# A change to a kernel

A Trainium2 kernel in raw Bass for eight cores. Each change is traced through the code before it is run; then its result is given, and at the end why.

## The inputs

From the reference program:

~~~python
kernel_name = 'mk_macaron_d1_jaxref_r8_2299a0'
~~~

The reference program's inputs, by name, type and shape, before any split over the cores:

~~~text
L0_attn_x: float32 [4, 1024, 128]
L0_attn_Wq: float32 [128, 128]
L0_attn_bq: float32 [128]
L0_attn_Wk: float32 [128, 128]
L0_attn_bk: float32 [128]
L0_attn_Wv: float32 [128, 128]
L0_attn_bv: float32 [128]
L0_attn_Wo: float32 [128, 128]
L0_attn_bo: float32 [128]
L0_ffn_Wg: float32 [128, 8]
L0_ffn_bg: float32 [8]
L0_ffn_W1: float32 [8, 128, 512]
L0_ffn_b1: float32 [8, 512]
L0_ffn_W2: float32 [8, 512, 128]
L0_ffn_b2: float32 [8, 128]
~~~

## The kernel

This version passes the check below. Parts that the changes do not touch are left out, as marked.

~~~python
from contextlib import ExitStack
import numpy as np
import concourse.bass as bass
import concourse.mybir as mybir
F32 = mybir.dt.float32
F32R = mybir.dt.float32r
U32 = mybir.dt.uint32
ALU = mybir.AluOpType
ACT = mybir.ActivationFunctionType
AX = mybir.AxisListType
P = 128
D = 128
B, S = 4, 1024
CORES = 8
CORES_PER_SEQ = CORES // B
OWN = S // CORES_PER_SEQ
# ... lines 17 to 20 left out
HC = F // P
CH = 512
CT = CH // P
# ... lines 24 to 31 left out
BUSY = {("turn_xn",): 3, ("max", 0, 3): 2, ("max", 0, 4): 3, ("max", 0, 5): 3, ("place", 0): 4}
# ... lines 33 to 35 left out
UNIT = 2
LAG = 2
H, DH = 16, 8
HG = 4
G = H // HG
SLOT = P // HG
ROWS = SLOT // DH
PARTS = ROWS - 1
SUM_ROW = 1
KT = S // P
QT = OWN // P
HALF = 512
PAIR = 2
RING = 7
QUERY, KEY, QUERY_SWAPPED, KEY_SWAPPED, VALUE = range(5)
MATS = 5
ATT_LOADS = 6 + G
# ... lines 53 to 57 left out
def wait(eng, sem, n):
    if n > 0:
        eng.wait_ge(sem, n)
def three_pass(pe, out, lhs, rhs, start, stop, passes=range(3)):
    pairs = ((0, 0), (1, 0), (0, 1))
    for n in passes:
        a, b = pairs[n]
        ins = pe.matmul(out, lhs[a], rhs[b], start=start and n == 0, stop=stop and n == len(pairs) - 1)
    return ins
# ... lines 67 to 69 left out
    def sb(self, name, shape, dt=F32):
        return self.ctx.enter_context(self.nc.sbuf_tensor(f"{self.tag}_{name}", shape, dt))
    def psum(self, name, shape):
        return self.ctx.enter_context(self.nc.psum_tensor(f"{self.tag}_{name}", shape, F32))
    def sem(self, name):
        return self.ctx.enter_context(self.nc.semaphore(f"{self.tag}_{name}"))
class Kept:
    def __init__(self, nc, ctx):
        k = Scope(nc, ctx, "kept")
        self.x_all = k.sb("x_all", [P, TILES * D])
# ... lines 80 to 94 left out
        self.raw = [self.region[:, 0:OWN], self.region[:, OWN:OWN + S]]
        self.xn_others = self.region[:, 3 * F:4 * F]
        self.att_w_raw = self.region[:, (W_RING // 2) * 2 * F:][:, 0:MATS * D].rearrange("p (m d) -> p m d", m=MATS)
        self.att_w = [k.sb(f"att_w_{p}", [P, MATS, D], F32R) for p in ("hi", "lo")]
        self.wo = k.sb("wo", [P, G, D])
        self.b_qk = k.sb("b_qk", [P, MATS])
        self.b_v = k.sb("b_v", [P, 1])
        self.wo_flat = k.sb("wo_flat", [P, D])
        self.b_o = k.sb("b_o", [P, D])
        self.rope = k.sb("rope", [P, 2, S])
        self.xn = k.sb("xn", [P, QT, D])
        self.att_stats = k.sb("att_stats", [P, QT, 6])
        self.att_mean_var = k.sb("att_mean_var", [P, QT, 2])
        self.att_var_eps = k.sb("att_var_eps", [P, QT])
        self.att_rstd = k.sb("att_rstd", [P, QT])
        self.high = [k.sb("high_q", [P, OWN], F32R), k.sb("high_k", [P, S], F32R)]
        self.low = [k.sb("low_q", [P, OWN], F32R), k.sb("low_k", [P, S], F32R)]
        self.first_query = k.sb("first_query", [P, OWN], F32R)
        self.spread = k.sb("spread", [P, ROWS + HG * (P + SLOT)], F32R)
        self.max_rows = k.sb("max_rows", [P, HG])
        self.neg_max_part = k.sb("neg_max_part", [P, 2, QT, HG])
# ... lines 116 to 131 left out
def part(h):
    return slice(h * OWN, (h + 1) * OWN)
def att_statistics(dve, kept, h):
    base = 2 * QT * h
    for t in range(QT):
        at = slice(h * OWN + t * P, h * OWN + (t + 1) * P)
        dve.bn_stats(kept.att_stats[:, t, :], kept.x_all[:, at]).then_inc(kept.ln_step, 1)
    dve.wait_ge(kept.ln_step, base + QT)
    for t in range(QT):
        dve.bn_aggr(kept.att_mean_var[:, t, :], kept.att_stats[:, t, :]).then_inc(kept.ln_step, 1)
    dve.wait_ge(kept.ln_step, base + 2 * QT)
# ... lines 143 to 146 left out
def att_normalise(dve, kept, h):
    dve.wait_ge(kept.rstd_ready, h + 1)
    for t in range(QT):
        at = slice(h * OWN + t * P, h * OWN + (t + 1) * P)
# ... lines 151 to 156 left out
def rotate(dve, kept, m, h, made, swapped, filled, read):
    a, b = kept.xn[:, :, :].rearrange("p t d -> p (t d)"), kept.raw[m][:, part(h)]
    high = kept.high[m][:, part(h)]
    for table, (out, bank, w) in enumerate(((a, made, m), (b, swapped, m + 2))):
        dve.wait_ge(*filled[table])
        dve.scalar_tensor_tensor(out, bank, kept.b_qk[:, w:w + 1], kept.rope[:, table, part(h)],
                                 ALU.add, ALU.mult).then_inc(read[table][0], 1)
    for sem, n in read:
# ... lines 165 to 175 left out
def fill_spread(pool, kept):
    pool.memset(kept.spread[:, :].bitcast(F32), 0.0).then_inc(kept.spread_filled, 1)
    pool.wait_ge(kept.spread_filled, 1)
    out = kept.spread[:, ROWS:].rearrange("p (j c) -> p j c", j=HG)[:, :, 0:SLOT:ROWS]
    pool.tensor_copy(out, kept.ident[:, 0:HG * DH].rearrange("p (j d) -> p j d", j=HG)).then_inc(kept.spread_filled, 1)
def spread(kept, j, r):
    return kept.spread[:, j * P + ROWS - r:(j + 1) * P + ROWS - r]
def place_queries(sp, kept, out, g, done):
    rows = slice(g * P // ROWS, (g + 1) * P // ROWS)
    for r, p in enumerate((kept.high, kept.high, kept.low)):
        sp.dma_start(out[r::ROWS, :].bitcast(F32), p[QUERY][rows, :].bitcast(F32)).then_inc(done, 16)
def place_keys(sp, kept, out, g, j, h, done, low_waited=None):
    rows = slice((g * HG + j) * DH, (g * HG + j + 1) * DH)
    for r, p in ((0, kept.high), (2, kept.high), (1, kept.low)):
        if p is kept.low and low_waited is not None:
            sp.wait_ge(*low_waited)
        sp.dma_start(out[j * SLOT + r:(j + 1) * SLOT:ROWS, j, :].bitcast(F32),
                     p[KEY][rows, part(h)].bitcast(F32)).then_inc(done, 16)
def ffn_phase(nc, tag, kept, n_tokens, ffn, first, c_dram, out_dram):
# ... lines 195 to 198 left out
    with ExitStack() as ctx:
        ph = Scope(nc, ctx, tag)
# ... lines 201 to 283 left out
        UNITS = HC // UNIT
# ... lines 285 to 296 left out
        def _(sp):
# ... lines 298 to 306 left out
            if first:
                sp.dma_start(x_all[:, 0:CH].rearrange("p (t d) -> p t d", d=D),
# ... lines 309 to 312 left out
                for e in range(E):
# ... lines 314 to 316 left out
                    sp.dma_start(w_raw[:, e % W_RING, F:2 * F].rearrange("p (c d) -> p c d", d=D),
# ... lines 318 to 321 left out
                    if e == 2:
                        sp.dma_start(x_all[:, CH:].rearrange("p (t d) -> p t d", d=D),
# ... lines 324 to 331 left out
                sp.dma_start(kept.wo_flat[:, :], ffn["Wo"]).then_inc(kept.att_loaded, 16)
                sp.dma_start(kept.b_o[:, :], ffn["b_o"].partition_broadcast(P)).then_inc(kept.att_loaded, 16)
                for g in range(G):
                    sp.dma_start(kept.wo[0::ROWS, g, :], ffn["Wo"][g * P // G:(g + 1) * P // G, :]).then_inc(kept.att_loaded, 16)
# ... lines 336 to 348 left out
            else:
# ... lines 350 to 353 left out
                sp.dma_start(out_dram.rearrange("(t p) d -> p t d", p=P),
                             x_all[:, tokens(0)].rearrange("p (t d) -> p t d", d=D)).then_inc(stored, 16)
                sp.wait_ge(stored, 16)
        @block.gpsimd
        def _(pool):
            if first:
                pool.memset(kept.wo[:, :, :], 0.0).then_inc(filled, 1)
# ... lines 361 to 381 left out
        def _(dve):
            steps = [0]
            def step(ins):
                ins.then_inc(dve_step, 1)
# ... lines 386 to 450 left out
            def hidden_low(i, n):
                dve.wait_ge(hi_ready, UNITS * i + (n + 1))
# ... lines 453 to 484 left out
            def body(k, first_chunk, last):
                for e in range(E):
# ... lines 487 to 505 left out
                    for n in range(UNITS):
# ... lines 507 to 515 left out
                    if first and last and e == 3:
                        att_normalise(dve, kept, 0)
                        dve.wait_ge(bias_filled, 1)
                        dve.tensor_tensor(kept.b_o[:, :], kept.b_o[:, :], g_bank[:, 0:D], ALU.add).then_inc(bias_added, 1)
# ... lines 520 to 531 left out
                    if first and first_chunk and e + SPLIT_AHEAD == E:
                        dve.tensor_copy(kept.own_keys, slot_rows(kept, OWN)).then_inc(kept.first_filled, 1)
                        last_rows = ident.rearrange("p (j d r) -> p j d r", j=HG, r=ROWS)[:, :, :, ROWS - 1]
# ... lines 535 to 559 left out
        def _(act):
# ... lines 561 to 571 left out
            def gelu(k, e, n):
                i = k * E + e
                if i >= H_RING:
                    act.wait_ge(lo_ready, UNITS * (i - H_RING) + n + 1)
# ... lines 576 to 597 left out
            def body(k, first_chunk, last):
                for e in range(E):
# ... lines 600 to 602 left out
                    for n in range(UNITS):
# ... lines 604 to 606 left out
                        if first and last and (e, n) == (4, UNITS - 1):
# ... lines 608 to 613 left out
                        if not last and (e, n) == (E - 1, UNITS - 1):
                            gate_out(k + 1, t_use("gate", k))
            bodies(body)
            for n in range(UNITS):
                hidden_high(LAST, n)
        @block.tensor
        def _(pe):
            def turn(n, ins_of):
                wait(pe, t_drained, n)
                for t in range(CT):
                    ins = ins_of(t)
                ins.then_inc(t_filled, 1)
# ... lines 626 to 634 left out
            def logits(k, n):
                pe.wait_ge(t_drained, n + 1)
                for t in range(CT):
                    ins = pe.matmul(g_ps[:, t, :], xn_whole[:, t * P:(t + 1) * P], kept.wg[:, :], start=False, stop=t == CT - 1)
                ins.then_inc(g_filled, 1)
# ... lines 640 to 660 left out
            def second_product(i):
                e = i % E
                wait(pe, y_scaled, i - 1)
                for c in range(HC):
                    if c % UNIT == 0:
                        pe.wait_ge(lo_ready, UNITS * i + c // UNIT + 1)
                    at = slice(F + c * P, F + (c + 1) * P)
                    ins = three_pass(pe, y_ps[:, i % 2, :], [w_hi[:, e, at], w_lo[:, e, at]],
                                     [h_hi[:, i % 2, c, :], h_lo[:, i % 2, c, :]], c == 0, c == HC - 1)
                ins.then_inc(w2_done, 1)
            if first:
                pe.wait_ge(filled, FILLED)
                keep_busy(pe, h_ps[:, 0, :], kept.wo[:, 0, :], kept.wo[:, :, :].rearrange("p t c -> p (t c)"), BUSY_FFN[0])
# ... lines 674 to 678 left out
            turn_xn(0, t_use("xn", -1))
            if first:
                pe.wait_ge(w_high_act, 1)
            keep_busy(pe, h_ps[:, 0, :], kept.w_hi[:, 0, 0:P], kept.w_hi[:, 0, 0:CH], BUSY_LOGITS)
            logits(0, t_use("xn", -1))
            keep_busy(pe, h_ps[:, 0, :], kept.w_hi[:, 0, 0:P], kept.w_hi[:, 0, 0:CH], 0 if first else BUSY_HIDDEN)
            if first:
                pe.wait_ge(b_ready, 1)
            pe.wait_ge(xhi_ready, 1)
            def body(k, first_chunk, last):
                for e in range(E):
                    i = k * E + e
                    if first and first_chunk:
                        pe.wait_ge(w_split, e + 1)
                    if not first_chunk and e == 0:
                        pe.wait_ge(xlo_ready, k + 1)
                    first_product(k, e)
                    if first_chunk and e == GATE_AT:
                        turn_gate(0, t_use("gate", -1))
                    if not last and e == E - 1:
                        turn_gate(k + 1, t_use("gate", k))
                    if not first_chunk and e == LAG:
                        turn_result(k - 1)
                    if first and last and e == 4:
                        pe.wait_ge(kept.xn_ready, QT)
                        turn(t_use("att_xn", NCH), lambda t: pe.transpose(t_ps[:, t * P:(t + 1) * P], kept.xn[:, t, :], ident))
                    if first and last and e == 2:
                        pe.wait_ge(kept.att_loaded, 16 * ATT_LOADS)
                        pe.wait_ge(logit_read, NCH)
                        pe.matmul(g_bank[:, 0:D], kept.b_v[:, :].to_broadcast([P, P]), kept.wo_flat[:, :], start=True,
                                  stop=True).then_inc(bias_filled, 1)
                    if first and last and e in (5, 6):
                        m, what = ((KEY, "att_key"), (QUERY, "att_query"))[e - 5]
                        pe.wait_ge(kept.att_w_split, 2)
                        pe.wait_ge(bias_added, 1)
                        pe.wait_ge(t_drained, t_use(what, NCH))
                        wait(pe, logit_read, NCH)
                        wait(pe, swapped_read, e - 5)
                        project(pe, kept, t_ps[:, :], m, 0).then_inc(t_filled, 1)
                        project(pe, kept, g_bank[:, :], m + 2, 0).then_inc(swapped_filled, 1)
                    if i >= LAG:
                        second_product(i - LAG)
                    if not last and e == 1:
                        turn_xn(k + 1, t_use("xn", k))
                    if not last and e == 3:
                        logit_bias(k + 1)
                        logits(k + 1, t_use("xn", k))
            def own_maximum(n):
                if n == 0:
                    pe.wait_ge(kept.query_placed[0], 16 * PARTS)
                    pe.wait_ge(gelu_done, HC * NCH * E)
                    pe.wait_ge(kept.own_placed[0], 16 * PARTS)
                for q in (2 * n, 2 * n + 1):
                    ins = pe.matmul(h_ps[:, q, :], kept.first_query[:, q * P:(q + 1) * P], kept.own_keys[:, 0, :],
                                    start=True, stop=True)
                ins.then_inc(own_max_filled, 1)
            bodies(body)
            second_product(LAST - 1)
            if first:
                for n in range(OWN_FIRST):
                    own_maximum(n)
            second_product(LAST)
            turn_result(NCH - 1)
def attention_phase(nc, tag, kept):
    x_all, ident = kept.x_all, kept.ident
    with ExitStack() as ctx:
        ph = Scope(nc, ctx, tag)
        BLOCKS = OWN // SLOT
        DEN_STEPS = 4
        SLOTS = (RING + 1) // 2
        query = [kept.first_query, ph.sb("query", [P, OWN], F32R)]
        query_max = ph.sb("query_max", [P, 2, OWN], F32R)
        key_more = ph.sb("key", [P, 4, HG, OWN], F32R)
        keys = [(kept.own_keys, key_more[:, 0]), (key_more[:, 1], key_more[:, 2]), (kept.xn_keys, key_more[:, 3])]
        value = ph.sb("value", [P, KT, H, SLOT])
        neg_max_part = kept.neg_max_part
        neg_max = ph.sb("neg_max", [P, QT, HG])
        max_cols = ph.sb("max_cols", [P, QT, P])
        prob = kept.region[:, :].rearrange("p (k j s) -> p k j s", k=2, j=HG)
        head_sum = ph.sb("head_sum", [P, 2, OWN])
# ... lines 759 to 764 stand in the diff
        query_filled = ph.sem("query_filled")
        exp_loaded = ph.sem("exp_loaded")
        filled = ph.sem("filled")
        key_filled = [ph.sem(f"key_filled{n}") for n in range(len(keys))]
        key_zeroed = ph.sem("key_zeroed")
        value_filled = ph.sem("value_filled")
        values_filled = ph.sem("values_filled")
        pro_filled = ph.sem("pro_filled")
        pro_drained = [ph.sem(f"pro_drained{n}") for n in range(SLOTS)]
        own_placed, query_placed = kept.own_placed, kept.query_placed
        a_filled = ph.sem("a_filled")
        a_drained = ph.sem("a_drained")
        bo_added = ph.sem("bo_added")
        key_placed = [ph.sem(f"key_placed{j}") for j in range(HG)]
        max_joined = ph.sem("max_joined")
        max_ready = ph.sem("max_ready")
        s_filled = ph.sem("s_filled")
        exp_done = ph.sem("exp_done")
        o_done = ph.sem("o_done")
        sum_ready = ph.sem("sum_ready")
        den_step = ph.sem("den_step")
# ... lines 786 to 791 stand in the diff
        EXPS = PAIR * POS
        def unit(u):
            j, rest = divmod(u, 2 * QT)
            return j, rest // 2, rest % 2
        PAIRS_OF_MAX = HG * QT // 2
        start = [("max", 0, 1), ("turn_xn",), ("max", 0, 2), ("max", 0, 3), ("project",), ("max", 0, 4), ("max", 0, 5)]
        start += [("place", 0), ("max", 0, 6), ("place", 1), ("max", 0, 7)]
        start += [("max", 1, n) for n in range(PAIRS_OF_MAX)] + [("turn_max",)]
        readers = {"project": 2, "place": 2, "values": 2}
        start_slot = {u: (1, 3, 0)[n % 3] for n, u in enumerate(start)}
        start_slot[("values",)] = 2
        def start_banks(u):
            return all_ps[:, 2 * start_slot[u]:2 * start_slot[u] + 2, :]
        def start_drained(u):
            return pro_drained[start_slot[u]]
        def start_count(u):
            if u == ("values",):
                return readers["values"]
            return sum(readers.get(v[0], 1) for v in start[:start.index(u) + 1] if start_slot[v] == start_slot[u])
        def start_place(u):
            return start.index(u) + 1
        def placed(t):
            return 16 * PARTS * (0, 1, 3, 5)[t]
        S_RING = RING // 2
# ... lines 816 to 824 stand in the diff
            for p in range(POS):
                at_once = 3 - p % 2 if g == 0 and p < 12 else 2
                if g == G - 2 and not coming:
# ... lines 828 to 835 stand in the diff
        early = a_order[:EARLY]
        later_uses = [[[use for use in uses if use not in early] for uses in group] for group in a_uses]
        def place(t, u):
            return a_order.index((t, u))
        def a_bank(n):
            return ring_ps[:, n % A_RING, :]
        def s_bank(n):
            return ring_ps[:, A_RING + n % S_RING, :]
        WIDE = RING // PAIR
# ... lines 845 to 859 stand in the diff
            sp.wait_ge(query_filled, 1)
            place_queries(sp, kept, query[1], 1, query_placed[1])
            sp.wait_ge(kept.low_ready[KEY], 2)
            sp.wait_ge(key_filled[1], 2)
            both = key_more[:, 1:3]
            for j in range(HG):
                rows = slice((HG + j) * DH, (HG + j + 1) * DH)
# ... lines 867 to 872 stand in the diff
                    if t < G:
                        if t < len(keys):
                            sp.wait_ge(key_filled[t], 2 * HG)
                        else:
                            sp.wait_ge(s_filled, EXPS * (t - len(keys) + 1))
                        sp.wait_ge(key_placed[j], placed(t - 1))
                        for h in range(2):
                            place_keys(sp, kept, keys[t % len(keys)][h], t, j, h, key_placed[j])
# ... lines 881 to 886 stand in the diff
            att_root(pool, kept, 1)
            pool.wait_ge(kept.xn_ready, 2 * QT)
            for h in range(2):
                at = slice(h * QT, (h + 1) * QT)
                pool.memset(value[:, at, :, :], 0.0).then_inc(value_filled, 1)
                pool.wait_ge(value_filled, 2 * h + 1)
                pool.memset(value[:, at, :, SUM_ROW:SUM_ROW + 1], 1.0).then_inc(value_filled, 1)
            pool.memset(max_cols[:, :, :], 0.0).then_inc(filled, 1)
            def fill(out):
                pool.memset(out.bitcast(F32), 0.0).then_inc(key_zeroed, 1)
            pool.wait_ge(kept.low_ready[KEY], 2)
            fill(keys[2][1])
            pool.wait_ge(values_filled, 1)
            fill(keys[2][0])
            pool.wait_ge(key_zeroed, 2)
            for j in range(HG):
                for n in range(2):
                    pool.memset(keys[2][n][j * SLOT:(j + 1) * SLOT, j, :].bitcast(F32), 1.0).then_inc(key_filled[2], 1)
            pool.wait_ge(key_filled[2], 2 * HG)
            x = x_all[:, part(0)].rearrange("p (t d) -> p t d", d=D)
            pool.tensor_tensor(x, x, kept.b_o[:, :].unsqueeze(1).to_broadcast([P, QT, D]), ALU.add).then_inc(bo_added, 1)
            for s in range(G - 1):
                pool.wait_ge(den_step, DEN_STEPS * (s + 1))
                pool.tensor_tensor(head_sum[:, s % 2, :], head_sum[:, s % 2, :], den_back[:, :], ALU.mult).then_inc(head_scaled, 1)
        @block.vector
        def _(dve):
            def start_maximum(h, n):
                u = ("max", h, n)
                j, q = divmod(2 * n, QT)
                dve.wait_ge(pro_filled, start_place(u))
                dve.tensor_reduce(neg_max_part[:, h, q:q + 2, j], start_banks(u), AX.X, ALU.max,
                                  negate=True).then_inc(start_drained(u), 1)
            def maximum(t, u):
                n = place(t, u)
                if u == 0:
                    dve.wait_ge(max_ready, t)
                dve.wait_ge(a_filled, n + 1)
                j, q, h = unit(u)
                dve.tensor_reduce(neg_max_part[:, h, q, j:j + 1], a_bank(n), AX.X, ALU.max,
                                  negate=True).then_inc(a_drained, 1)
            cols = max_cols[:, :, :].rearrange("p q (j c) -> p q j c", c=SLOT)
            def max_columns(t):
                for out in (neg_max[:, :, :], cols[:, :, :, ROWS - 1].bitcast(F32R)):
                    dve.tensor_tensor(out, neg_max_part[:, 0], neg_max_part[:, 1], ALU.min).then_inc(max_joined, 1)
                dve.wait_ge(max_joined, 2 * (t + 1))
                dve.tensor_tensor(cols[:, :, :, 2 * ROWS - 1], neg_max[:, :, :], cols[:, :, :, ROWS - 1],
                                  ALU.subtract).then_inc(max_ready, 1)
            def queries_with_max(t, bank, drained):
                dve.tensor_tensor(query_max[:, t % 2, :], query[t % 2][:, :].bitcast(F32), bank, ALU.add).then_inc(drained, 1)
            def den(s, n):
                dve.wait_ge(den_step, DEN_STEPS * s + n)
                blocks = block_sum[:, :, :]
                if n == 0:
                    if s < G - 1:
                        dve.wait_ge(sum_ready, s + 1)
                    else:
                        dve.wait_ge(o_done, KT * G)
                    ins = dve.transpose(blocks.rearrange("p b c -> p (b c)"), head_sum[:, s % 2, :] if s < G - 1 else o_ps[:, :])
                elif n == 1:
                    ins = dve.reciprocal(den_r[:, :], block_sum[:, :, SUM_ROW])
                elif n == 2:
                    ins = dve.tensor_copy(blocks, den_r[:, :].unsqueeze(2).to_broadcast([P, BLOCKS, SLOT]))
                elif n == 3:
                    wait(dve, head_scaled, s)
                    ins = dve.transpose(den_back[:, :], blocks.rearrange("p b c -> p (b c)"))
                ins.then_inc(den_step, 1)
            att_statistics(dve, kept, 1)
            start_maximum(0, 1)
            att_normalise(dve, kept, 1)
            start_maximum(0, 2)
            start_maximum(0, 3)
            start_maximum(0, 4)
            u = ("project",)
            rotate(dve, kept, KEY, 1, start_banks(u)[:, 0, :], start_banks(u)[:, 1, :],
                   [(pro_filled, start_place(u))] * 2, [(start_drained(u), start_count(u) - 1), (start_drained(u), start_count(u))])
            for n in range(5, PAIRS_OF_MAX):
                start_maximum(0, n)
            for n in range(PAIRS_OF_MAX):
                start_maximum(1, n)
            for n in range(PAIRS_OF_MAX - 3, PAIRS_OF_MAX):
                dve.wait_ge(start_drained(("max", 1, n)), start_count(("max", 1, n)))
            dve.wait_ge(filled, 1)
            max_columns(0)
            for t, u in early[:EARLY_READ]:
                maximum(t, u)
            turn = ("turn_max",)
            dve.wait_ge(pro_filled, start_place(turn))
            queries_with_max(0, start_banks(turn)[:, 0, :], start_drained(turn))
            for t, u in early[EARLY_READ:]:
                maximum(t, u)
            def add_output(bank, done):
                dve.wait_ge(bo_added, 1)
                dve.tensor_tensor(x_all[:, part(0)], x_all[:, part(0)], bank, ALU.add).then_inc(done, 1)
            for g in range(G):
                for p in range(POS):
                    for t, u in later_uses[g][p]:
# ... lines 983 to 1006 stand in the diff
            dve.wait_ge(out_added, 1)
            for q, at in enumerate(tiles):
                dve.wait_ge(out_done, q + 2)
                dve.tensor_tensor(x_all[:, at], x_all[:, at], out_tile(s, q), ALU.add).then_inc(out_added, 1)
        @block.scalar
        def _(act):
            act.activation(den_r[0:1, 0:1], kept.ones_row[0:1, 0:1], ACT.Exp).then_inc(exp_loaded, 1)
            u = ("turn_xn",)
            act.wait_ge(pro_filled, start_place(u))
            act.activation(kept.xn_others, start_banks(u)[:, 0, :], ACT.Copy).then_inc(start_drained(u), 1)
            for h in range(2):
                act.activation(keys[1][h], slot_rows(kept, OWN), ACT.Copy).then_inc(key_filled[1], 1)
            def take_keys(j):
                u = ("place", j // 2)
                act.wait_ge(pro_filled, start_place(u))
                act.wait_ge(kept.max_rows_filled, 1)
                act.activation(keys[0][1][:, j, :], start_banks(u)[:, j % 2, :], ACT.Identity,
                               bias=kept.max_rows[:, j:j + 1]).then_inc(start_drained(u), 1)
            def take_values(h):
                u = ("values",)
                act.wait_ge(values_filled, h + 1)
                act.wait_ge(value_filled, 2 * (h + 1))
                act.activation(value[:, h * QT:(h + 1) * QT, :, 0::ROWS],
                               start_banks(u)[:, h, :].rearrange("p (t h d) -> p t h d", t=QT, h=H), ACT.Copy).then_inc(start_drained(u), 1)
            take_values(0)
            for j in range(HG):
                take_keys(j)
            take_values(1)
# ... lines 1035 to 1041 stand in the diff
                    k, pair = divmod(p, PAIRS)
                    wait(act, o_done, g * KT + (k - 1))
                    if g < G - 1:
                        for n in range(PAIR):
                            act.wait_ge(s_filled, g * EXPS + (PAIR * p + n + 1))
                            act.activation(prob[:, k % 2, pair * PAIR + n, :], s_bank(g * EXPS + PAIR * p + n), ACT.Exp,
                                           scale=SCALE).then_inc(exp_done, 1)
                    else:
                        heads = slice(pair * PAIR, (pair + 1) * PAIR)
                        act.wait_ge(s_filled, g * EXPS + (PAIR * p + PAIR))
                        act.activation(prob[:, k % 2, heads, :], wide_bank(p), ACT.Exp,
                                       scale=SCALE).then_inc(exp_done, PAIR)
                    if p == SUMS_AT and g > 0:
                        take_sums(g - 1)
        @block.tensor
        def _(pe):
            def busy(out, n):
                keep_busy(pe, out, kept.w_hi[:, 0, 0:P], kept.w_hi[:, 0, 0:OWN], n)
            def make(u):
                first, second = start_banks(u)[:, 0, :], start_banks(u)[:, 1, :]
                wait(pe, start_drained(u), start_count(u) - readers.get(u[0], 1))
                busy(first, BUSY.get(u, 0))
                if u[0] == "turn_xn":
                    pe.wait_ge(kept.xn_ready, 2 * QT)
                    for t in range(QT):
                        ins = pe.transpose(first[:, t * P:(t + 1) * P], kept.xn[:, t, :], ident)
                elif u[0] == "project":
                    pe.wait_ge(start_drained(("turn_xn",)), start_count(("turn_xn",)))
                    project(pe, kept, first, KEY, 1)
                    ins = project(pe, kept, second, KEY_SWAPPED, 1)
                elif u[0] == "place":
                    heads = (2 * u[1], 2 * u[1] + 1)
                    pe.wait_ge(kept.spread_filled, 2)
                    pe.wait_ge(kept.high_ready[KEY], 2)
                    for j in heads:
                        for r in (0, 2):
                            pe.matmul((first, second)[j % 2], spread(kept, j, r), kept.high[KEY][:, part(1)], start=r == 0, stop=False)
                    pe.wait_ge(kept.low_ready[KEY], 2)
                    for j in heads:
                        ins = pe.matmul((first, second)[j % 2], spread(kept, j, 1), kept.low[KEY][:, part(1)], start=False, stop=True)
                elif u[0] == "max":
                    j, q = divmod(2 * u[2], QT)
                    if q == 0:
                        if u[1] == 0:
                            pe.wait_ge(own_placed[j], 16 * PARTS)
                        else:
                            placing = ("place", j // 2)
                            pe.wait_ge(start_drained(placing), start_count(placing) - 1 + j % 2)
                    for n, out in enumerate((first, second)):
                        ins = pe.matmul(out, query[0][:, (q + n) * P:(q + n + 1) * P], keys[0][u[1]][:, j, :], start=True, stop=True)
                elif u[0] == "turn_max":
                    pe.wait_ge(max_ready, 1)
                    for q in range(QT):
                        ins = pe.transpose(first[:, q * P:(q + 1) * P], max_cols[:, q, :], ident)
                ins.then_inc(pro_filled, 1)
            def value_tile(n):
                h, t = divmod(n, QT)
                u = ("values",)
                out = start_banks(("values",))[:, h, t * D:(t + 1) * D]
                at = slice(n * P, (n + 1) * P)
                if h == 1:
                    ins = pe.matmul(out, kept.xn_others[:, t * P:(t + 1) * P], kept.att_w_raw[:, VALUE, :], start=True, stop=True)
                else:
                    ins = three_pass(pe, out, [kept.xn_t[:, p, at] for p in range(2)], [w[:, VALUE, :] for w in kept.att_w], True, True)
                if t == QT - 1:
                    ins.then_inc(values_filled, 1)
            def maximum(t, u):
                n = place(t, u)
                j, q, h = unit(u)
                wait(pe, a_drained, n - A_RING + 1)
                if u == 0:
                    pe.wait_ge(query_placed[t % 2], 16 * PARTS * (t // 2 + 1))
                if (q, h) == (0, 0):
                    pe.wait_ge(key_placed[j], placed(t))
                pe.matmul(a_bank(n), query[t % 2][:, q * P:(q + 1) * P], keys[t % len(keys)][h][:, j, :],
                          start=True, stop=True).then_inc(a_filled, 1)
            def turn_max(t):
                n = place(t, TURN)
                wait(pe, a_drained, n - A_RING + 1)
                pe.wait_ge(max_ready, t + 1)
                for q in range(QT):
                    ins = pe.transpose(a_bank(n)[:, q * P:(q + 1) * P], max_cols[:, q, :], ident)
                ins.then_inc(a_filled, 1)
            def take(use):
# ... lines 1126 to 1135 stand in the diff
                if i == 0:
                    if g == 0:
                        pe.wait_ge(start_drained(("values",)), start_count(("values",)))
                        pe.wait_ge(start_drained(("turn_max",)), start_count(("turn_max",)))
                    else:
                        pe.wait_ge(a_drained, place(g, TURN) + 1)
                if g < G - 1:
                    wait(pe, exp_done, g * EXPS + i - S_RING + 1)
                    out = s_bank(g * EXPS + i)
                else:
                    if n == 0:
                        pe.wait_ge(exp_done, g * EXPS + PAIR * max(p - WIDE + 1, 0))
                    out = wide_bank(p)[:, n, :]
                pe.matmul(out, keys[g % len(keys)][k // QT][:, pair * PAIR + n, k % QT * P:(k % QT + 1) * P], query_max[:, g % 2, :],
                          start=True, stop=True).then_inc(s_filled, 1)
            def sums(g, k):
                pe.wait_ge(exp_done, g * EXPS + HG * (k + 1))
                if k == 0:
                    wait(pe, sum_ready, g)
                for j in range(HG):
# ... lines 1156 to 1170 stand in the diff
                    for n in range(QT):
                        value_tile(n)
                if u[0:2] == ("max", 1) and u[2] < QT:
                    value_tile(QT + u[2])
            for n, use in enumerate(early):
                u = ("max", 1, PAIRS_OF_MAX - 2 + n // 2)
                pe.wait_ge(start_drained(u), start_count(u))
                take(use)
            make(start[-1])
            for g in range(G):
                for p in range(POS):
                    k, pair = divmod(p, PAIRS)
                    for n in range(PAIR):
                        score(g, p, n)
                        for use in later_uses[g][p][n:n + 1]:
                            take(use)
                    for use in later_uses[g][p][PAIR:]:
                        take(use)
                    if p == 0 and g > 0:
# ... lines 1190 to 1200 stand in the diff
        c_dram = [nc.dram_tensor(f"combine_weights{n}", (E, CH), F32, kind="Internal").ap() for n in range(3)]
        ffn_phase(nc, "ffn1", kept, S, a, True, c_dram[0:2], None)
        attention_phase(nc, "attn", kept)
        ffn_phase(nc, "ffn2", kept, OWN, a, False, c_dram[2:], out)
def constants():
    c = np.zeros((P, C_END), np.float32)
    c[:, C_ID:C_ID + P] = np.eye(P)
    c[:, C_IOTA:C_IOTA + CT * E] = np.tile(np.arange(E), CT)
    c[:, C_MB2] = np.arange(P) // E == 1
    c[:, C_SLOT:C_SLOT + HG] = np.arange(P)[:, None] // SLOT == np.arange(HG)
    return c
def token_order(core):
    return np.roll(np.arange(S), -OWN * (core % CORES_PER_SEQ))
def rotary_table(order):
    freq = 1.0 / 10000.0 ** (np.arange(0, DH, 2) / DH)
    freqs = np.concatenate((freq, freq))[::2]
    angle = order[None, :] * np.repeat(freqs, 2)[:, None]
    sign = np.where(np.arange(DH) % 2, 1, -1)[:, None]
    table = np.stack((np.cos(angle), sign * np.sin(angle)), axis=1)
    return np.tile(table, (H, 1, 1)).reshape(P, 2 * S).astype(np.float32)
def shared_arrays(inputs):
    a = {n: np.ascontiguousarray(inputs["L0_ffn_" + n]) for n in ("Wg", "bg", "W1", "b1", "W2", "b2")}
    swapped = np.arange(D) ^ 1
    q, k, v = (inputs["L0_attn_W" + n] for n in "qkv")
    a["W"] = np.stack((q, k, q[:, swapped], k[:, swapped], v))
    q, k, v = (inputs["L0_attn_b" + n] for n in "qkv")
    a["b_qk"] = np.stack((q, k, q[swapped], k[swapped], v), axis=1)
    a["b_v"] = np.ascontiguousarray(inputs["L0_attn_bv"])
    a["b_o"] = np.ascontiguousarray(inputs["L0_attn_bo"])
    a["Wo"] = np.ascontiguousarray(inputs["L0_attn_Wo"])
    a["constants"] = constants()
    return a
def core_arrays(x, core):
    order = token_order(core)
    return {"x": np.ascontiguousarray(x[core // CORES_PER_SEQ][order]), "rope": rotary_table(order)}
def kernel(**inputs):
    import concourse.bacc as bacc
    from concourse.bass_utils import run_bass_kernel_spmd
    nc = bacc.Bacc("TRN2", target_bir_lowering=False, num_devices=1)
    inputs = {n: np.asarray(v) for n, v in inputs.items()}
    shared = shared_arrays(inputs)
    arrays = [shared | core_arrays(inputs["L0_attn_x"], core) for core in range(CORES)]
    args = {n: nc.dram_tensor(f"in_{n}", v.shape, mybir.dt.from_np(v.dtype), kind="ExternalInput").ap()
            for n, v in arrays[0].items()}
    out = nc.dram_tensor("out_0", (OWN, D), F32, kind="ExternalOutput").ap()
    program(nc, args, out)
    r = run_bass_kernel_spmd(nc, [{f"in_{n}": v for n, v in a.items()} for a in arrays], core_ids=list(range(CORES)))
    return np.concatenate([r.results[core]["out_0"] for core in range(CORES)]).reshape(B, S, D)
~~~

## The check

Each version is built for the chip and then run in the instruction-level simulator with its race detector on. The run must end, and the outputs must be finite and agree with the reference within bounds. A version can fail by a data race, a semaphore race, a deadlock, NaN or inf, wrong values, a read of memory that it has not written, or a refusal by the build. The simulator fills memory that was never written with NaN and refuses most reads of bytes that still belong to an earlier tile.

## Change 1, to the kernel above

~~~diff
--- before.py
+++ after.py
@@ -759,6 +759,7 @@
         block_sum = ph.sb("block_sum", [P, BLOCKS, SLOT])
         den_r = ph.sb("den_r", [P, BLOCKS])
         den_back = ph.sb("den_back", [P, OWN])
+        packed = ph.sb("packed", [(G - 1) * P // G, OWN])
         all_ps = ph.psum("all_ps", [P, RING + 1, OWN])
         ring_ps = all_ps[:, 0:RING, :]
         o_ps = all_ps[:, RING, :]
@@ -786,6 +787,7 @@
         out_added = ph.sem("out_added")
         head_scaled = ph.sem("head_scaled")
         out_done = ph.sem("out_done")
+        packed_done = ph.sem("packed_done")
         UNITS = HG * QT * 2
         PAIRS = HG // PAIR
         POS = PAIRS * KT
@@ -816,9 +818,9 @@
         A_RING = RING - S_RING
         SUMS_AT = 1
         DEN_AT = range(2, 2 + DEN_STEPS)
-        OUTPUT_AT, LAST_OUTPUT_AT = 9, POS - 1
+        OUTPUT_AT = POS - 1
         TURN_AT = POS - 2
-        TURN, OUTPUT = UNITS, UNITS + 1
+        TURN = UNITS
         a_uses = [[[] for p in range(POS)] for g in range(G)]
         coming = [(t, u) for t in range(1, G) for u in range(UNITS)]
         for g in range(G - 1):
@@ -828,8 +830,6 @@
                     at_once = 0
                 a_uses[g][p] = [coming.pop(0) for n in range(at_once)]
             a_uses[g][TURN_AT].append((g + 1, TURN))
-            if g > 0:
-                a_uses[g][OUTPUT_AT].append((g, OUTPUT))
         assert not coming
         EARLY, EARLY_READ = 4, 2
         a_order = [use for g in range(G) for p in range(POS) for use in a_uses[g][p]]
@@ -845,15 +845,7 @@
         def wide_bank(p):
             return ring_ps[:, p % WIDE * PAIR:(p % WIDE + 1) * PAIR, :]
         def out_tile(s, q):
-            if s == G - 1:
-                return ring_ps[:, q, 0:D]
-            bank = a_bank(place(s + 1, OUTPUT)) if s < G - 2 else ring_ps[:, RING - 1, :]
-            return bank[:, q * D:(q + 1) * D]
-        def wait_output(eng, s):
-            if s < G - 2:
-                eng.wait_ge(a_filled, place(s + 1, OUTPUT) + 1)
-            else:
-                eng.wait_ge(out_done, s - (G - 2) + 1)
+            return ring_ps[:, q, 0:D] if s == G - 1 else ring_ps[:, RING - 1, q * D:(q + 1) * D]
         block = ctx.enter_context(nc.Block())
         @block.sync
         def _(sp):
@@ -867,6 +859,9 @@
                 for r, p in enumerate((kept.high, kept.low, kept.high)):
                     sp.dma_start(both[j * SLOT + r:(j + 1) * SLOT:ROWS, :, j, :].bitcast(F32),
                                  p[KEY][rows, :].bitcast(F32).rearrange("p (h s) -> p h s", h=2)).then_inc(key_placed[j], 16)
+            def pack(s):
+                sp.wait_ge(head_scaled, s + 1)
+                sp.dma_start(packed[s * P // G:(s + 1) * P // G, :], head_sum[0::ROWS, s % 2, :]).then_inc(packed_done, 16)
             for g in range(G):
                 t = g + 2
                 for j in range(HG):
@@ -881,6 +876,8 @@
                 if g < 2:
                     sp.wait_ge(s_filled, EXPS * g + 2)
                     place_queries(sp, kept, query[g % 2], g + 2, query_placed[g % 2])
+                if g > 0:
+                    pack(g - 1)
         @block.gpsimd
         def _(pool):
             pool.memset(query[1][:, :].bitcast(F32), 0.0).then_inc(query_filled, 1)
@@ -983,24 +980,21 @@
                         n = place(t, u)
                         if u < UNITS:
                             maximum(t, u)
-                        elif u == TURN:
+                        else:
                             dve.wait_ge(a_filled, n + 1)
                             queries_with_max(t, a_bank(n), a_drained)
-                        else:
-                            dve.wait_ge(a_filled, n + 1)
-                            add_output(a_bank(n), a_drained)
                         if u == UNITS - 1:
                             dve.wait_ge(a_drained, place(t, u) + 1)
                             max_columns(t)
                     if p in DEN_AT and g > 0:
                         den(g - 1, p - DEN_AT[0])
-            wait_output(dve, G - 2)
+            dve.wait_ge(out_done, 1)
             add_output(ring_ps[:, RING - 1, :], out_added)
             s = G - 1
             for n in range(DEN_STEPS):
                 den(s, n)
             dve.wait_ge(den_step, DEN_STEPS * G)
-            wait_output(dve, s - 2)
+            dve.wait_ge(packed_done, 16 * (s - 1))
             tiles = [slice(q * P, (q + 1) * P) for q in range(QT)]
             for at in tiles:
                 dve.tensor_tensor(head_sum[:, s % 2, at], o_ps[:, at], den_back[:, at], ALU.mult).then_inc(head_scaled, 1)
@@ -1035,7 +1029,7 @@
             def take_sums(s):
                 act.wait_ge(o_done, KT * (s + 1))
                 if s >= 2:
-                    wait_output(act, s - 2)
+                    act.wait_ge(packed_done, 16 * (s - 1))
                 act.activation(head_sum[:, s % 2, :], o_ps[:, :], ACT.Copy).then_inc(sum_ready, 1)
             for g in range(G):
                 for p in range(POS):
@@ -1126,10 +1120,8 @@
                 t, u = use
                 if u < UNITS:
                     maximum(t, u)
-                elif u == TURN:
+                else:
                     turn_max(t)
-                else:
-                    output(t - 1)
             def score(g, p, n):
                 k, pair = divmod(p, PAIRS)
                 i = PAIR * p + n
@@ -1156,15 +1148,18 @@
                     ins = pe.matmul(o_ps[j * SLOT:(j + 1) * SLOT, :], value[:, k, g * HG + j, :], prob[:, k % 2, j, :],
                                     start=k == 0, stop=k == KT - 1)
                 ins.then_inc(o_done, 1)
-            def output(s):
-                if s < G - 2:
-                    pe.wait_ge(a_drained, place(s + 1, OUTPUT) - A_RING + 1)
+            def packed_outputs():
+                pe.wait_ge(packed_done, 16 * (G - 1))
                 for q in range(QT):
-                    pe.wait_ge(head_scaled, s + 1 + (q if s == G - 1 else 0))
-                    ins = pe.matmul(out_tile(s, q), head_sum[:, s % 2, q * P:(q + 1) * P], kept.wo[:, s, :],
+                    ins = pe.matmul(out_tile(0, q), packed[:, q * P:(q + 1) * P], kept.wo_flat[0:(G - 1) * P // G, :],
                                     start=True, stop=True)
-                    if s == G - 1 or q == QT - 1:
-                        ins.then_inc(out_done if s >= G - 2 else a_filled, 1)
+                ins.then_inc(out_done, 1)
+            def last_outputs():
+                s = G - 1
+                for q in range(QT):
+                    pe.wait_ge(head_scaled, s + 1 + q)
+                    pe.matmul(out_tile(s, q), head_sum[:, s % 2, q * P:(q + 1) * P], kept.wo[:, s, :],
+                              start=True, stop=True).then_inc(out_done, 1)
             for u in start[:-1]:
                 make(u)
                 if u == ("max", 0, 1):
@@ -1190,11 +1185,11 @@
                         sums(g - 1, KT - 1)
                     if k >= 1 and pair == PAIRS - 1:
                         sums(g, k - 1)
-                    if (g, p) == (G - 1, LAST_OUTPUT_AT):
-                        output(g - 1)
+                    if (g, p) == (G - 1, OUTPUT_AT):
+                        packed_outputs()
             sums(G - 1, KT - 1)
             busy(ring_ps[:, RING - 2, :], BUSY_DEN)
-            output(G - 1)
+            last_outputs()
 def program(nc, a, out):
     with ExitStack() as ctx:
         kept = Kept(nc, ctx)
~~~

### Trace

1. The diff, in order.
 - `packed`, SBUF F32 `[(G - 1) * P // G, OWN]` = [96, 512], and semaphore `packed_done` are new.
 - `OUTPUT_AT` becomes POS-1 = 15. The `OUTPUT` use leaves `a_uses`, so the A ring order is shorter.
 - `out_tile` loses its A-ring branch, and `wait_output` goes.
 - SP gains `pack(s)`, called at the end of each g > 0: `head_sum` to `packed` by DMA.
 - DVE loses the output branch, waits `out_done` 1, then `packed_done` 32 before it writes `head_sum` slot 1.
 - ACT in `take_sums(s >= 2)` waits `packed_done` 16*(s-1).
 - PE replaces `output` with `packed_outputs` (bank 6) and `last_outputs` (banks 0 to 3).

2. Shapes. G = 16/4 = 4, SLOT = 32, ROWS = 4. `head_sum[0::ROWS, s % 2, :]` takes partitions 0, 4, ..., 124, so 32 rows of 512. The destination rows are 0:32, 32:64 and 64:96. Does the row order match `wo_flat`? The values sit at slot columns `0::ROWS`, so partition j*32 + 4d carries head j, element d, and becomes packed row 32s + 8j + d. The passing load `kept.wo[0::ROWS, g, :]` takes `ffn["Wo"][g * P // G:(g + 1) * P // G, :]`, the same order. The sum over 96 rows equals the three former products.

3. Operands of the new matmul. `packed[:, q*P:(q+1)*P]` is [96, 128] F32 and `wo_flat[0:96, :]` is [96, 128] F32, both starting at partition 0. Four outputs of 128 fp32 fill one 2 KiB bank. Each has `start=True`, but each is a single complete product on its own columns, so clearing the bits of a neighbour harms no sum. `wo_flat` is a tensor of its own, loaded in ffn1, and PE waited `att_loaded` at `16 * ATT_LOADS` there. Legal and written.

4. Bank 6. Who else uses `ring_ps[:, RING - 1, :]` at that time? A_RING = 7 - 3 = 4, so the score banks are 4 to 6 for g < 3. In g = 3 `wide_bank` uses WIDE = 3 pairs, banks 0 to 5. The `exp_done` wait at g = 3, p = 0 asks for 3*EXPS, so all earlier reads of bank 6 are done. DVE reads it after `out_done` 1, which only `packed_outputs` reaches first. It closes there.

5. The A ring without OUTPUT. UNITS = 32 and `coming` has 96 entries. Group 0 takes 30 by p = 11 and 38 by p = 15, group 1 takes 32, and group 2 the remaining 26 by p = 12. TURN stays at p = 14, after unit 31 of its t. Every A use still has one DVE drain increment: `maximum` or `queries_with_max`. `place(...)` recomputes the counts, so no number is left behind.

6. Is there a cycle through `pack`? `pack(0)` comes in SP's g = 1 trip, after the last key and query placements. It needs `head_scaled` 1, which comes from Pool after `den_step` 4, made in g = 1 at p = 2..5. `pack(1)` needs `head_scaled` 2, in g = 2. `pack(2)` needs 3, made in g = 3 at p = 2..5, while PE waits for 48 only at p = 15. ACT's wait at g = 3, p = 1 needs 16, supplied by work of groups 1 and 2. No cycle results.

7. `head_scaled` has two incrementing engines. Pool gives 1 to 3, and DVE gives 4 to 7. DVE's `den(3, 3)` waits `head_scaled` 3 before its own increments, so `pack(2)`'s wait of 3 is met by Pool alone. That one is ordered.

8. `packed_done` takes three DMAs of +16 each: `pack(0)`, `pack(1)`, `pack(2)`. Waits: ACT at 16 (`take_sums(2)`), PE at 48, DVE at 32. Can a wait be met by the wrong DMA? PE's 48 is the full total. DVE's 32 follows `dve.wait_ge(out_done, 1)`, which follows PE's 48, so that is also ordered.

9. ACT's 16 is different. It is meant to say that `pack(0)` has read `head_sum` slot 0, which `take_sums(2)` then overwrites. Is `pack(1)` issued only after `pack(0)` has completed? SP's g = 2 trip has t = 4, so `if t < G` is false and `g < 2` is false. What remains is `sp.wait_ge(head_scaled, 2)` and the DMA. `head_scaled` 2 comes from Pool after `den_step` 8, from `den(1, ...)` after `sum_ready` 2, from `take_sums(1)`, which waits only `o_done` because s = 1 < 2. None of this chain waits on `packed_done`. Therefore `pack(0)` and `pack(1)` may both be in flight when ACT waits for 16.

10. Does SP's own queue order them? The Trainium skill's DMA page says completion is not FIFO per issuing engine, and that with two DMAs in flight on one semaphore a wait can pass early because the later DMA's engine completions fill the count. Each pack has 32 rows, so k = 16 and each DMA adds sixteen separate ones. Eight from each satisfy ACT's 16 while half of `pack(0)` is outstanding. In time, about one group separates the two issues, so values would normally come out right; but no line creates the order.

11. How does the surrounding code treat this case? `sp.wait_ge(key_placed[j], placed(t - 1))` stands before `place_keys` adds to the same semaphore, so earlier additions have landed before new ones start. `pack` has no such line on `packed_done`. `pack(2)` is reached only after `take_sums(2)`, thus after ACT's wait, so the pair at fault is `pack(0)` with `pack(1)`.

12. Remaining places. Pool's multiply of slot s precedes `pack(s)` by `head_scaled`. `packed` rows are written once and read after 48. `last_outputs` keeps the per-q `head_scaled` waits 4 to 7. `packed` adds 2 KiB per partition; the total cannot be formed from the printed lines.

13. Forecast. Arithmetic, banks and progress hold. The one open place is ACT's `packed_done` 16, which increments of two unordered DMAs can meet; it holds by structure on every schedule, and the data hazard on `head_sum` slot 0 hangs on the same wait. A semaphore race is expected first, with some doubt about whether the detector treats DMAs of one queue as ordered.

Verdict before the run: it fails with a semaphore race (chance of passing: 30 in 100).

### Result

The version failed with a semaphore race.

~~~text
SemaphoreRace: Activation (I-2167) waits for semaphore $198 attn_packed_done >= 16, which can be met by SP (I-1513) (incremented it to 16) and also by SP (I-1515) (incremented it to 32): on hardware the wait may pass after either.
~~~

## Trying a fix

Steps 9 to 11 found this fault. Activation's `packed_done` >= 16 is the wait in `take_sums(2)`; SP I-1513 is `pack(0)` and I-1515 is `pack(1)`. The repair tried here makes each pack start only after the earlier increments of `packed_done` have landed.

~~~diff
--- before.py
+++ after.py
@@ -862,4 +862,5 @@
             def pack(s):
                 sp.wait_ge(head_scaled, s + 1)
+                wait(sp, packed_done, 16 * s)
                 sp.dma_start(packed[s * P // G:(s + 1) * P // G, :], head_sum[0::ROWS, s % 2, :]).then_inc(packed_done, 16)
             for g in range(G):
~~~

`pack(1)` now follows the full 16 of `pack(0)`, and `pack(2)` follows 32, so ACT's 16 names `pack(0)` alone. The new waits depend only on DMAs already issued, so they add no cycle; at s = 0 the helper emits nothing. PE's 48 and DVE's 32 keep their meaning. The remaining risk is a fault hidden behind the first, such as an ordering that the removed A-ring outputs had supplied; none shows in the printed lines. Chance of passing: 88 in 100.

The patched version passed the check.

The run confirms that waiting for `16 * s` before each pack removes the race; the patched version was not run on a chip. The patch cures the fault and keeps the packed product. It gives up the overlap of `pack(0)` with `pack(1)`, and of `pack(1)` with `pack(2)`. The wait at s = 2 is more than ACT needs, since `pack(2)` already follows ACT's wait. No other printed place needs mending.

## Why change 1 failed

The deciding rule rests on the Trainium skill's DMA page: completion is not FIFO per issuing engine, so a partial total proves an earlier DMA only if the increments that the total does not count are ordered after those it counts or after the wait. Before the change, ACT's `wait_output(act, s - 2)` at s = 2 waited on `a_filled`, counted by PE matmuls and transposes, which complete in program order. By that page a chip could overwrite `head_sum` slot 0 while `pack(0)` still reads it, though more than a group of work lies between.

The trace in hindsight. Steps 9 and 10 decided it, and both hold. The result settles the doubt in step 13: the detector does not treat two DMAs of one queue as completing in order. Step 8's clearing of DVE's 32 and PE's 48 agrees with the one wait reported and with the pass of the patched version. Step 11 had already pointed to the cure, the wait that stands before `place_keys`. The hazard on `head_sum` slot 0 hangs on the same wait, so the patched version closes it too.

To carry over. When a change makes several DMAs count on one semaphore and an engine waits for a partial total that no earlier wait of its own already covers (as DVE's `out_done` 1 covers its 32), check that each DMA that the total does not count is issued only after the full count of those it counts has been waited for, or only after the engine's own wait for the partial total; one issuing queue does not supply that order.
